# A change to a kernel

A Trainium2 kernel in Tile for eight cores. Each change is traced through the code before it is run; then its result is given, and at the end why.

## The inputs

From the reference program:

~~~python
kernel_name = 'mk_adaln_d1_jaxref_r8_71baa8'
_drawn_inputs = setup_float32
def setup_float32(seed: int=0):
    np.random.seed(seed)
    _w = jnp.asarray
    def _L0_attn_setup():
        import jax, jax.numpy as jnp
        import numpy as np
        HIDDEN = 256
        KEY = 256
        EPS = 1e-05
        key = jax.random.key(0)
        k1, k2, k3 = jax.random.split(key, 3)
        B, S = (4, 256)
        x = jax.random.normal(k1, (B, S, HIDDEN), dtype=jnp.float32)
        bq = 1.0 / np.sqrt(HIDDEN)
        qkv = jax.random.uniform(k2, (HIDDEN, KEY * 3), minval=-bq, maxval=bq, dtype=jnp.float32)
        bo = 1.0 / np.sqrt(KEY)
        o_proj = jax.random.uniform(k3, (KEY, HIDDEN), minval=-bo, maxval=bo, dtype=jnp.float32)
        gamma = jnp.ones((HIDDEN,), dtype=jnp.float32)
        beta = jnp.zeros((HIDDEN,), dtype=jnp.float32)
        return {'x': x, 'qkv': qkv, 'o_proj': o_proj, 'gamma': gamma, 'beta': beta}
    _L0_attn_in = _L0_attn_setup()
    def _L0_ffn_setup():
        import jax, jax.numpy as jnp
        import numpy as np
        TOP_K = 4
        key = jax.random.key(0)
        ks = jax.random.split(key, 8)
        B, S, D, E, H, HS = (2, 256, 256, 16, 128, 512)
        scaled = lambda k, shape, fan: jax.random.normal(k, shape, jnp.float32) * fan ** (-0.5)
        return {'x': jax.random.normal(ks[0], (B, S, D), jnp.float32), 'w_router': scaled(ks[1], (D, E), D), 'we1': scaled(ks[2], (E, D, H), D), 'we3': scaled(ks[3], (E, D, H), D), 'we2': scaled(ks[4], (E, H, D), H), 'ws1': scaled(ks[5], (D, HS), D), 'ws3': scaled(ks[6], (D, HS), D), 'ws2': scaled(ks[7], (HS, D), HS)}
    _L0_ffn_in = _L0_ffn_setup()
    _L0_c = _w((lambda *s: np.random.randn(*s).astype(np.float32) * 0.05)(2, 256))
    _L0_wmod = _w((lambda *s: np.random.randn(*s).astype(np.float32) * 0.05)(256, 6 * 256) * 256 ** (-0.5))
    _d = {'L0_attn_x': _L0_attn_in['x'], 'L0_attn_qkv': _L0_attn_in['qkv'], 'L0_attn_o_proj': _L0_attn_in['o_proj'], 'L0_attn_gamma': _L0_attn_in['gamma'], 'L0_attn_beta': _L0_attn_in['beta'], 'L0_ffn_w_router': _L0_ffn_in['w_router'], 'L0_ffn_we1': _L0_ffn_in['we1'], 'L0_ffn_we3': _L0_ffn_in['we3'], 'L0_ffn_we2': _L0_ffn_in['we2'], 'L0_ffn_ws1': _L0_ffn_in['ws1'], 'L0_ffn_ws3': _L0_ffn_in['ws3'], 'L0_ffn_ws2': _L0_ffn_in['ws2'], 'L0_c': _L0_c, 'L0_wmod': _L0_wmod}
    _x0 = _d['L0_attn_x']
    _d['L0_attn_x'] = jax.random.normal(jax.random.fold_in(jax.random.key(0), 1), (2, 1024, 256), dtype=_x0.dtype)
    del _x0
    return _d
def setup_float32(seed=0):
    import zlib
    import numpy as np
    out = dict(_drawn_inputs(seed))
    spreads = {'L0_attn_gamma': (1.0, 0.6), 'L0_attn_beta': (0.0, 0.8)}
    factors = {'L0_attn_qkv': 5.127,
     'L0_attn_o_proj': 5.288,
     'L0_ffn_w_router': 3.585,
     'L0_ffn_we1': 3.366,
     'L0_ffn_we3': 3.273,
     'L0_ffn_we2': 3.227,
     'L0_ffn_ws1': 7.321,
     'L0_ffn_ws3': 6.899,
     'L0_ffn_ws2': 6.845}
    for name, (base, spread) in spreads.items():
        noise = np.random.default_rng([zlib.crc32(name.encode()), seed]).standard_normal(out[name].shape)
        drawn = base * np.exp(spread * noise) if base else spread * noise
        out[name] = jnp.asarray(drawn.astype(out[name].dtype))
    for name, factor in factors.items():
        out[name] = (out[name] * factor).astype(out[name].dtype)
    return out
def setup_inputs():
    return {k: jnp.asarray(v).astype(jnp.bfloat16) for k, v in setup_float32(0).items()}
~~~

## The kernel

This version passes the check below.

~~~python
import ml_dtypes
import numpy as np
import concourse.bass as bass
from concourse import mybir
from concourse.libnrt import PhysicalAddress, get_dma_mask_from_physical, logical_to_physical_core_id
BF = mybir.dt.bfloat16
F16 = mybir.dt.float16
F32 = mybir.dt.float32
I32 = mybir.dt.int32
AF = mybir.ActivationFunctionType
ALU = mybir.AluOpType
AX = mybir.AxisListType
ENG = mybir.EngineType
NEG = -1e30
EPS = 1e-5
NARM = 512
def input_shard_spec():
    return {"L0_attn_x": ("core_a", None, None), "L0_c": ("core_a", None)}
def mask_table():
    t = np.zeros((4, 128, 512), np.float32)
    p = np.arange(128)
    for j in range(4):
        for m in range(4):
            ok = (j ^ m) <= j
            bad = (p[None, :] > p[:, None]) | ((p[None, :] == p[:, None]) & (not ok))
            t[j, :, 128 * m : 128 * m + 128] = np.where(bad, NEG, 0.0)
    return t.astype(ml_dtypes.bfloat16)
def phys_of(arm, rank):
    lg = arm.logical - arm.logical % 8 + rank
    return logical_to_physical_core_id(lg, arm.node_id_4, trn_type="TRN2")
def engines(src, dsts, n):
    free = 0xFFFF
    for d in dsts:
        free &= get_dma_mask_from_physical(src, d)
    mine = [e for e in range(16) if free >> e & 1][:n]
    assert len(mine) == n
    return sum(1 << e for e in mine)
class InOrder:
    def __init__(self, eng, link):
        self.eng, self.link, self.prev, self.on = eng, link, None, True
    def __getattr__(self, name):
        op = getattr(self.eng, name)
        def call(*args, **kw):
            inst = op(*args, **kw)
            if self.on:
                if self.prev is not None:
                    self.link(inst, self.prev, "written order")
                self.prev = inst
            return inst
        return call
def kernel(tc, ins, outs):
    nc = tc.nc
    out = outs[0]
    x = ins["L0_attn_x"]
    g, sy = nc.gpsimd, nc.sync
    mask_d = nc.inline_tensor(mask_table(), name="mask_tab")
    cw_d = [nc.dram_tensor(f"cw_dram{k}", [16, 128], BF) for k in range(2)]
    def dep(inst, on, cls, why):
        tc.add_manual_dep(inst.ins, on.ins.name, mybir.DependencyInfo(cls, mybir.DependencyReason.DATA), reason=why)
    def after(inst, on, why):
        dep(inst, on, mybir.DependencyClass.Sync, why)
    def behind(inst, on, why):
        dep(inst, on, mybir.DependencyClass.NoSync, why)
    v, s, t = InOrder(nc.vector, behind), InOrder(nc.scalar, behind), InOrder(nc.tensor, behind)
    p = InOrder(nc.gpsimd, behind)
    with (
        tc.sbuf_pool(name="sb", bufs=1) as sb,
        tc.sbuf_pool(name="wk", bufs=4) as wk,
        tc.psum_pool(name="ps", bufs=1) as pp,
    ):
        T = lambda shape, dt, name: sb.tile(shape, dt, name=name)
        B = lambda name, bank: pp.tile([128, 512], F32, name=name, tag=f"b{bank}", bufs=1)
        H = lambda name, bank, dt=F16: pp.tile([128, 1024], dt, name=name, tag=f"b{bank}", bufs=1)
        cT = T([128, 2], BF, "cT")
        s.dma_start(out=cT[:], in_=ins["L0_c"][0].rearrange("(k c) -> k c", c=2))
        xq = T([128, 2, 256], BF, "xq")
        xv = x[0].rearrange("(k p j) d -> j p k d", p=128, j=4)
        for arm in tc.SwitchCoreId([ENG.SP], n=128):
            sy.dma_start(out=xq[:], in_=xv[arm.logical % 4])
        s.preload_act_table_set("natural_log_exp_and_others")
        wmod = T([128, 2, 1536], BF, "wmod")
        wmv = ins["L0_wmod"].rearrange("(k c) n -> k c n", c=2)
        g.dma_start(out=wmod[:, :, 256:512], in_=wmv[:, :, 256:512])
        ident = T([128, 128], BF, "ident")
        qkv = T([128, 2, 768], BF, "qkv")
        qkv_v = ins["L0_attn_qkv"].rearrange("(c k) n -> k c n", c=2)
        sy.dma_start(out=wmod[:, :, 0:256], in_=wmv[:, :, 0:256])
        sy.dma_start(out=qkv[:, :, 0:512], in_=qkv_v[:, :, 0:512])
        gb_ = T([128, 2, 2], BF, "gb_")
        sy.dma_start(out=gb_[:, 0], in_=ins["L0_attn_gamma"].rearrange("(c k) -> k c", c=2))
        sy.dma_start(out=gb_[:, 1], in_=ins["L0_attn_beta"].rearrange("(c k) -> k c", c=2))
        sy.dma_start(out=qkv[:, :, 512:768], in_=qkv_v[:, :, 512:768])
        wo = T([128, 2, 256], BF, "wo")
        sy.dma_start(out=wo[:], in_=ins["L0_attn_o_proj"].rearrange("(c k) n -> k c n", c=2))
        sy.dma_start(out=wmod[:, :, 768:1536], in_=wmv[:, :, 768:1536])
        wr = T([128, 2, 16], BF, "wr")
        ws1 = T([128, 2, 512], BF, "ws1")
        ws3 = T([128, 2, 512], BF, "ws3")
        ws2 = T([128, 4, 256], BF, "ws2")
        w1 = T([128, 16, 2, 128], BF, "w1")
        w3 = T([128, 16, 2, 128], BF, "w3")
        w2 = T([128, 16, 256], BF, "w2")
        sy.dma_start(out=wr[:], in_=ins["L0_ffn_w_router"].rearrange("(k c) n -> k c n", c=2))
        frac = T([128, 128], BF, "frac")
        ones = T([128, 512], BF, "ones")
        v.memset(frac[:], 1.0 / 128.0)
        v.memset(ones[:], 1.0)
        fin = T([128, 8, 2, 256], BF, "fin")
        v.memset(fin[:, 1:5], 0.0)
        zT = T([128, 4, 2, 2, 128], F16, "zT")
        zn = T([128, 4, 2, 256], F16, "zn")
        eps = T([128, 1], F32, "eps")
        one = T([128, 1], F32, "one")
        lg = T([128, 2, 28], F32, "lg")
        half = T([128, 1], F32, "half")
        one32 = T([128, 128], F32, "one32")
        id16 = T([128, 128], F16, "id16")
        id32 = T([128, 128], F32, "id32")
        gbf = T([128, 2, 2], F32, "gbf")
        gk = T([128, 2], F32, "gk")
        wo16 = T([128, 2, 256], F16, "wo16")
        masks = T([128, 512], BF, "masks")
        g.affine_select(
            out=ident[:], in_=ones[:, 0:128], pattern=[[1, 128]], compare_op=ALU.is_equal, fill=0.0, base=0, channel_multiplier=-1,
        )
        g.memset(eps[:], EPS)
        g.memset(one[:], 1.0)
        g.memset(half[:], -0.5)
        g.memset(fin[:, 5:8], 0.0)
        pid = g.partition_id()
        g.dma_start(out=masks[:], in_=mask_d[bass.ds(pid % 4, 1)].rearrange("o p k -> (o p) k"))
        def warm(n, bank=7):
            wp = B("wp", bank)
            for _ in range(n):
                t.matmul(wp[:], lhsT=frac[:], rhs=ones[:], start=True, stop=True)
        with tc.collective(
            replica_groups=[list(range(8))], shared_outs=[zT[:, 1:4], zn[:, 1:4], fin[:, 1:8]], sems=6
        ) as cc:
            zsem, fsem = cc.sems[0:4], cc.sems[4:6]
            e1 = T([128, 2], F32, "e1")
            scT = T([128, 2], BF, "scT")
            st = T([128, 2, 6], F32, "st")
            mv = T([128, 2, 2], F32, "mv")
            rs = T([128, 2], F32, "rs")
            xm = T([128, 2, 256], F16, "xm")
            h = T([128, 2, 256], F16, "h")
            st2 = T([128, 2, 6], F32, "st2")
            mv2 = T([128, 2, 2], F32, "mv2")
            rs2 = T([128, 2], F32, "rs2")
            wT = T([128, 3, 2, 256], F16, "wT")
            mm = T([128, 2, 256], F16, "mm")
            bqv = T([128, 4], F16, "bqv")
            qb = T([128, 2], F32, "qb")
            bvo = T([128, 256], F32, "bvo")
            vg = T([128, 2, 256], F16, "vg")
            vo = T([128, 2, 256], F16, "vo")
            base = T([128, 2, 256], F32, "base")
            gab = T([128, 256], F32, "gab")
            gs = T([128, 256], F32, "gs")
            ga = T([128, 256], F32, "ga")
            sbc = T([128, 2, 2], F32, "sbc")
            gcol = T([128, 2, 2], F32, "gcol")
            gcs = T([128, 2, 2], F32, "gcs")
            diag = T([128, 4, 128], F32, "diag")
            rows = T([128, 2, 256], F32, "rows")
            gbm, rgb = rows[:, 0], rows[:, 1]
            def rstd(dst, var):
                s.activation(dst, var, AF.Ln, bias=eps[:])
                s.activation(dst, dst, AF.Exp, scale=-0.5)
            def modrow(ps, off, first=True):
                for c in range(2):
                    t.matmul(
                        ps[:, 0:256], lhsT=scT[:, c : c + 1].to_broadcast([128, 128]), rhs=wmod[:, c, off : off + 256],
                        start=first and c == 0, stop=c == 1,
                    )
            s.activation(e1[:], cT[:], AF.Exp, scale=-1.0)
            s.dma_start(out=wmod[:, :, 512:768], in_=wmv[:, :, 512:768])
            v.tensor_scalar(e1[:], e1[:], 1.0, None, op0=ALU.add)
            v.reciprocal(e1[:], e1[:])
            v.tensor_tensor(scT[:], e1[:], cT[:], op=ALU.mult)
            def w_transpose(w, bank):
                tp = H("wtp", bank, BF)
                tv = tp[:, 0:512].rearrange("p (b d) -> p b d", b=2)
                for b in range(2):
                    for c in range(2):
                        t.transpose(
                            tv[:, b, 128 * c : 128 * c + 128],
                            qkv[:, c, 256 * w + 128 * b : 256 * w + 128 * b + 128], ident[:],
                        )
                return lambda: s.activation(wT[:, w], tv, AF.Copy)
            c1, sa = B("c1", 0), B("sa", 1)
            t.matmul(c1[:, 0:256], lhsT=frac[:], rhs=ones[:, 0:256], start=True, stop=False)
            warm(4)
            modrow(c1, 256, first=False)
            modrow(sa, 0)
            wt0 = w_transpose(0, 2)
            wt1 = w_transpose(1, 3)
            for k in range(2):
                v.bn_stats(st[:, k], xq[:, k])
            for k in range(2):
                v.bn_aggr(mv[:, k], st[:, k])
            rstd(rs[:], mv[:, :, 1])
            p.tensor_copy(id16[:], ident[:])
            p.memset(one32[:], 1.0)
            p.memset(lg[:], NEG)
            p.tensor_copy(gbf[:], gb_[:])
            p.tensor_scalar(gk[:], gbf[:, 0], 1.0 / 16.0, None, op0=ALU.mult)
            for k in range(2):
                v.scalar_tensor_tensor(xm[:, k], xq[:, k], mv[:, k, 0:1], c1[:, 0:256], op0=ALU.subtract, op1=ALU.mult)
            def modulated(k):
                v.scalar_tensor_tensor(h[:, k], xm[:, k], rs[:, k : k + 1], sa[:, 0:256], op0=ALU.mult, op1=ALU.add)
            def normal(k):
                v.tensor_scalar(zn[:, 0, k], h[:, k], mv2[:, k, 0:1], rs2[:, k : k + 1], op0=ALU.subtract, op1=ALU.mult)
            def z_transpose(k):
                ztp = H("ztp", k)
                for c in range(2):
                    t.transpose(ztp[:, 128 * c : 128 * c + 128], zn[:, 0, k, 128 * c : 128 * c + 128], id16[:])
                return v.tensor_copy(zT[:, 0, k], ztp[:, 0:256].rearrange("p (c i) -> p c i", c=2))
            modulated(0)
            v.bn_stats(st2[:, 0], h[:, 0])
            v.bn_aggr(mv2[:, 0], st2[:, 0])
            wt0()
            wt1()
            p.tensor_copy(wo16[:], wo[:])
            p.tensor_copy(id32[:], ident[:])
            small = B("small", 6)
            bps, qbp, psb = small[:, 0:4], small[:, 4:6], small[:, 6:12]
            for i in range(2):
                for b in range(2):
                    for c in range(2):
                        t.matmul(
                            bps[:, 2 * i + b : 2 * i + b + 1],
                            lhsT=qkv[:, c, 512 * i + 128 * b : 512 * i + 128 * b + 128], rhs=gb_[:, 1, c : c + 1],
                            start=c == 0, stop=c == 1,
                        )
            wt2 = w_transpose(2, 4)
            psg = B("psg", 7)
            modrow(psg, 512)
            s.activation(bqv[:], bps, AF.Copy)
            rstd(rs2[:, 0:1], mv2[:, 0, 1:2])
            modulated(1)
            v.tensor_scalar(gs[:], psg[:, 0:256], 0.0, 0.5, op0=ALU.is_ge, op1=ALU.subtract)
            normal(0)
            v.bn_stats(st2[:, 1], h[:, 1])
            mps = []
            for c in range(2):
                mp = B("mp", 2 + c)
                for b in range(2):
                    t.matmul(mp[:, 0:256], lhsT=wT[:, 0, b, 128 * c : 128 * c + 128], rhs=wT[:, 1, b], start=b == 0, stop=b == 1)
                s.activation(mm[:, c], mp[:, 0:256], AF.Copy, scale=gbf[:, 0, c : c + 1])
                mps.append(mp)
            for c in range(2):
                for b in range(2):
                    t.matmul(
                        qbp[:, c : c + 1], lhsT=wT[:, 1, b, 128 * c : 128 * c + 128], rhs=bqv[:, b : b + 1],
                        start=b == 0, stop=b == 1,
                    )
            v.bn_aggr(mv2[:, 1], st2[:, 1])
            evacs = [z_transpose(0)]
            for i, off in enumerate((768, 1024, 1280)):
                for c_ in range(2):
                    for c in range(2):
                        cols = slice(off + 128 * c_, off + 128 * c_ + 128) if i == 2 else slice(off + c_, off + 256, 2)
                        t.matmul(
                            psb[:, 2 * i + c_ : 2 * i + c_ + 1], lhsT=wmod[:, c, cols], rhs=scT[:, c : c + 1],
                            start=c == 0, stop=c == 1,
                        )
            sps = [B("sp0", 5), B("sp1", 1), B("sp2", 0)]
            t.matmul(sps[0][:], lhsT=ident[:], rhs=masks[:], start=True, stop=False)
            v.tensor_tensor(qb[:], qbp, gk[:], op=ALU.mult)
            wt2()
            rstd(rs2[:, 1:2], mv2[:, 1, 1:2])
            qT = T([128, 2, 256], F16, "qT")
            def q_rows(k):
                ks = slice(128 * k, 128 * k + 128)
                qps = []
                for c in range(2):
                    qp = B("qp", 2 + c)
                    for d in range(2):
                        t.matmul(qp[:, 0:128], lhsT=mm[:, d, 128 * c : 128 * c + 128], rhs=zT[:, 0, k, d], start=d == 0, stop=d == 1)
                    qps.append(qp)
                s.activation(qT[:, 0, ks], qps[0][:, 0:128], AF.Identity, bias=qb[:, 0:1], scale=gk[:, 0:1])
                return v.tensor_scalar(qT[:, 1, ks], qps[1][:, 0:128], gk[:, 1:2], qb[:, 1:2], op0=ALU.mult, op1=ALU.add)
            normal(1)
            q_rows(0)
            vp = B("vp", 4)
            vpv = vp[:].rearrange("p (c e) -> p c e", c=2)
            for c in range(2):
                for b in range(2):
                    t.matmul(vpv[:, c], lhsT=wT[:, 2, b, 128 * c : 128 * c + 128], rhs=wo16[:, b], start=b == 0, stop=b == 1)
            evacs.append(z_transpose(1))
            s.activation(gcs[:, 0], psb[:, 4:6], AF.Abs, scale=1.6)
            v.tensor_scalar(gcs[:, 1], psb[:, 4:6], 0.0, 0.5, op0=ALU.is_ge, op1=ALU.subtract)
            v.scalar_tensor_tensor(gcol[:, 0], gcs[:, 0], 0.4, gcs[:, 1], op0=ALU.max, op1=ALU.mult)
            v.reciprocal(gcol[:, 1], gcol[:, 0])
            s.activation(gab[:], psg[:, 0:256], AF.Abs, scale=2.0)
            for c in range(2):
                s.activation(vg[:, c], vpv[:, c], AF.Copy, scale=gbf[:, 0, c : c + 1])
            for arm in tc.SwitchCoreId([ENG.Pool], n=NARM):
                r = arm.logical % 8
                me = arm.pa.phys
                to = [phys_of(arm, r ^ m) for m in range(1, 4)]
                for i, (buf, k) in enumerate(((zT, 0), (zT, 1), (zn, 0), (zn, 1))):
                    dsts = []
                    for m in range(1, 4):
                        pa = PhysicalAddress.from_phys(to[m - 1])
                        dsts.append(bass.Dst(buf[:, m, k], rid=pa.rid, pnc=pa.pnc, write_sem=zsem[i].sem))
                    cc.remote_dma_fused(
                        [bass.RemoteDMATransfer(dma_engine_mask=engines(me, to, 16), srcs=[buf[:, 0, k]], dsts=dsts)]
                    )
            for i, (buf, k) in enumerate(((zT, 0), (zT, 1), (zn, 0), (zn, 1))):
                cc.wait_inc(zsem[i], 48, acquire=[buf[:, 1:4, k]])
            def weights(o, i):
                after(sy.dma_start(out=o, in_=i), evacs[1], "weights behind the exchange")
            weights(ws1[:], ins["L0_ffn_ws1"].rearrange("(k c) n -> k c n", c=2))
            weights(ws3[:], ins["L0_ffn_ws3"].rearrange("(k c) n -> k c n", c=2))
            for q in range(2):
                es = slice(8 * q, 8 * q + 8)
                for w, nm in ((w1, "L0_ffn_we1"), (w3, "L0_ffn_we3")):
                    weights(w[:, es], ins[nm][es].rearrange("e (k c) h -> k e c h", c=2))
            weights(ws2[:], ins["L0_ffn_ws2"].rearrange("(n p) d -> p n d", p=128))
            weights(w2[:], ins["L0_ffn_we2"].rearrange("e h d -> h e d"))
            def own_scores(idx, qt, kh):
                for c in range(2):
                    t.matmul(
                        sps[idx][:, 0:128], lhsT=qT[:, c, 128 * qt : 128 * qt + 128], rhs=zT[:, 0, kh, c],
                        start=qt != kh and c == 0, stop=False,
                    )
            own_scores(0, 0, 0)
            bvp = psg[:, 256:512]
            for b in range(2):
                t.matmul(bvp, lhsT=bqv[:, 2 + b : 3 + b].to_broadcast([128, 128]), rhs=wo16[:, b], start=b == 0, stop=b == 1)
            ahead = q_rows(1)
            v.scalar_tensor_tensor(ga[:], gab[:], 0.5, gs[:], op0=ALU.max, op1=ALU.mult)
            s.activation(bvo[:], bvp, AF.Copy)
            after(
                p.tensor_tensor(
                    diag[:], id32[:].unsqueeze(1).to_broadcast([128, 4, 128]),
                    gcol[:].rearrange("p w c -> p (w c)").unsqueeze(2).to_broadcast([128, 4, 128]), op=ALU.mult,
                ), ahead, "behind the exchange",
            )
            for c in range(2):
                p.tensor_tensor(vo[:, c], vg[:, c], ga[:], op=ALU.mult)
            def bases(k):
                p.tensor_tensor(base[:, k], h[:, k], bvo[:], op=ALU.add)
                p.tensor_tensor(base[:, k], base[:, k], ga[:], op=ALU.mult)
                p.tensor_tensor(base[:, k], base[:, k], xq[:, k], op=ALU.add)
            nmx = T([128, 4], F32, "nmx")
            sm = T([128, 3], F32, "sm")
            rsum = T([128, 2], F32, "rsum")
            pn = T([128, 3, 4, 128], F16, "pn")
            pT = T([128, 3, 4, 128], F16, "pT")
            x1 = T([128, 2, 256], F32, "x1")
            x1g = T([128, 2, 256], F16, "x1g")
            st3 = T([128, 2, 6], F32, "st3")
            mv3 = T([128, 2, 2], F32, "mv3")
            rs3 = T([128, 2], F32, "rs3")
            oT = T([128, 2, 2, 128], F16, "oT")
            xh = T([128, 2, 256], F16, "xh")
            h2 = T([128, 2, 2, 128], BF, "h2")
            ss = T([128, 1], F32, "ss")
            def scores(idx, qt, kh):
                for c in range(2):
                    t.matmul(
                        sps[idx][:, 128:512].rearrange("p (m i) -> p m i", m=3), lhsT=qT[:, c, 128 * qt : 128 * qt + 128],
                        rhs=zT[:, 1:4, kh, c], start=False, stop=c == 1,
                    )
            def row_max(idx):
                v.reduce_max(nmx[:, idx : idx + 1], sps[idx][:], axis=AX.X, negate=True)
            def exps(idx, bias):
                s.activation(pn[:, idx].rearrange("p m i -> p (m i)"), sps[idx][:], AF.Exp, bias=bias, accum_out=sm[:, idx : idx + 1])
            def p_tr(idx, bank):
                tp = H("ptp", bank)
                for m in range(4):
                    t.transpose(tp[:, 128 * m : 128 * m + 128], pn[:, idx, m], id16[:])
                return lambda: v.tensor_copy(pT[:, idx].rearrange("p m i -> p (m i)"), tp[:, 0:512])
            def pv(op, parts, first, last):
                n = 8 * len(parts)
                i = 0
                for idx, kh in parts:
                    for c in range(2):
                        for m in range(4):
                            t.matmul(
                                op[:, 128 * c : 128 * c + 128], lhsT=zn[:, m, kh, 128 * c : 128 * c + 128], rhs=pT[:, idx, m],
                                start=first and i == 0, stop=last and i == n - 1,
                            )
                            i += 1
            def o_copy(op, k):
                v.tensor_copy(oT[:, k].rearrange("p c i -> p (c i)"), op[:, 0:256])
            def proj(k, bank):
                pr = B("pr", bank)
                for c in range(2):
                    t.matmul(pr[:, 0:256], lhsT=oT[:, k, c], rhs=vo[:, c], start=c == 0, stop=c == 1)
                v.scalar_tensor_tensor(x1[:, k], pr[:, 0:256], rsum[:, k : k + 1], base[:, k], op0=ALU.mult, op1=ALU.add)
            def ln2(k):
                hp = H("hp", 0)
                for c in range(2):
                    t.transpose(hp[:, 128 * c : 128 * c + 128], xh[:, k, c:256:2], id16[:])
                v.tensor_scalar(h2[:, k, 0], hp[:, 0:128], sbc[:, 1, 0:1], sbc[:, 0, 0:1], op0=ALU.mult, op1=ALU.add)
                v.tensor_scalar(h2[:, k, 1], hp[:, 128:256], sbc[:, 1, 1:2], sbc[:, 0, 1:2], op0=ALU.mult, op1=ALU.add)
            scores(0, 0, 0)
            bases(0)
            bases(1)
            t.matmul(sps[2][:], lhsT=ident[:], rhs=masks[:], start=True, stop=False)
            own_scores(1, 1, 0)
            scores(1, 1, 0)
            own_scores(2, 1, 1)
            scores(2, 1, 1)
            gp = B("gp", 4)
            t.matmul(gp[:], lhsT=one32[:], rhs=diag[:].rearrange("p w i -> p (w i)"), start=True, stop=True)
            for i in range(3):
                row_max(i)
            v.tensor_tensor(nmx[:, 3:4], nmx[:, 1:2], nmx[:, 2:3], op=ALU.min)
            exps(0, nmx[:, 0:1])
            p_tr(0, 3)()
            s.activation(sbc[:, 0], psb[:, 0:2], AF.Copy)
            s.activation(sbc[:, 1], psb[:, 2:4], AF.Identity, bias=one[:])
            exps(1, nmx[:, 3:4])
            exps(2, nmx[:, 3:4])
            s.activation(rows[:].rearrange("p w d -> p (w d)"), gp[:], AF.Copy)
            op0 = B("op0", 2)
            pv(op0, [(0, 0)], True, True)
            v.reciprocal(rsum[:, 0:1], sm[:, 0:1])
            o_copy(op0, 0)
            p_tr(1, 7)()
            proj(0, 4)
            v.bn_stats(st3[:, 0], x1[:, 0])
            v.bn_aggr(mv3[:, 0], st3[:, 0])
            rstd(rs3[:, 0:1], mv3[:, 0, 1:2])
            s.preload_act_table_set("silu_and_others")
            p_tr(2, 3)()
            op1 = B("op1", 1)
            pv(op1, [(1, 0)], True, False)
            v.tensor_tensor(ss[:], sm[:, 1:2], sm[:, 2:3], op=ALU.add)
            v.reciprocal(rsum[:, 1:2], ss[:])
            v.tensor_scalar(xh[:, 0], x1[:, 0], mv3[:, 0, 0:1], rs3[:, 0:1], op0=ALU.subtract, op1=ALU.mult)
            pv(op1, [(2, 1)], False, True)
            ln2(0)
            o_copy(op1, 1)
            def second_rows():
                v.bn_stats(st3[:, 1], x1[:, 1])
                yield
                v.bn_aggr(mv3[:, 1], st3[:, 1])
                yield
                p.tensor_scalar(rs3[:, 1:2], mv3[:, 1, 1:2], EPS, None, op0=ALU.add)
                p.tensor_tensor(rs3[:, 1:2], rs3[:, 1:2], half[:], op=ALU.pow)
                yield
                yield
                v.tensor_scalar(xh[:, 1], x1[:, 1], mv3[:, 1, 0:1], rs3[:, 1:2], op0=ALU.subtract, op1=ALU.mult)
            lr = T([128, 2, 20], F32, "lr")
            ex = T([128, 2, 24], F32, "ex")
            pick = T([128, 2, 16], F32, "pick")
            en = T([128, 2, 24], F32, "en")
            cs = T([128, 2], F32, "cs")
            cwb = T([128, 2, 16], BF, "cwb")
            cwT = T([16, 2, 128], BF, "cwT")
            cwe = T([128, 2, 16, 128], BF, "cwe")
            gt = T([128, 2, 5, 512], BF, "gt")
            def router(k):
                rp = B("rp", 0)
                for c in range(2):
                    t.matmul(rp[:, 0:16], lhsT=h2[:, k, c], rhs=wr[:, c], start=c == 0, stop=c == 1)
                v.tensor_scalar(lg[:, k, 0:16], rp[:, 0:16], 0.5, None, op0=ALU.mult)
                yield
                v.max(lg[:, k, 20:28], lg[:, k, 0:16])
                yield
                s.activation(ex[:, k], lg[:, k, 0:24], AF.Tanh, bias=lg[:, k, 20:21], scale=-1.0)
                v.memset(lg[:, k, 24:28], NEG)
                yield
                v.match_replace(lr[:, k], lg[:, k, 20:28], lg[:, k, 0:20], 2 * NEG)
                yield
                v.tensor_tensor(pick[:, k], lg[:, k, 0:16], lr[:, k, 0:16], op=ALU.is_gt)
                yield
                v.tensor_scalar(en[:, k], ex[:, k], 1.0, None, op0=ALU.add)
                yield
                v.reciprocal(en[:, k], en[:, k])
                yield
                v.scalar_tensor_tensor(en[:, k], ex[:, k], 1.0, en[:, k], op0=ALU.subtract, op1=ALU.mult)
                yield
                v.reduce_sum(cs[:, k : k + 1], en[:, k, 20:24], axis=AX.X)
                yield
                v.reciprocal(cs[:, k : k + 1], cs[:, k : k + 1])
                yield
                v.scalar_tensor_tensor(cwb[:, k], en[:, k, 0:16], cs[:, k : k + 1], pick[:, k], op0=ALU.mult, op1=ALU.mult)
                yield
            def spread(k):
                ctp = H("ctp", 5, BF)
                t.transpose(ctp[0:16, 0:128], cwb[:, k], ident[:])
                v.tensor_copy(cwT[:, k], ctp[0:16, 0:128])
                sy.dma_start(out=cw_d[k][:, :], in_=cwT[:, k])
                return sy.dma_start(
                    out=cwe[:, k].rearrange("p e i -> p (e i)"),
                    in_=cw_d[k][:, :].rearrange("e i -> (e i)").unsqueeze(0).to_broadcast([128, 2048]),
                )
            def up(k, blk, by_act=False, mid=None):
                pair = ((2, 3), (6, 7), (1, 4))[(5 * k + blk) % 3]
                ap_, bp_ = B("ap_", pair[0]), B("bp_", pair[1])
                for ps, sw, ew in ((ap_, ws1, w1), (bp_, ws3, w3)):
                    if mid and ps is bp_:
                        mid()
                    for o in range(4):
                        e = 4 * (blk - 1) + o
                        for c in range(2):
                            lw = sw[:, c, 128 * o : 128 * o + 128] if blk == 0 else ew[:, e, c]
                            t.matmul(ps[:, 128 * o : 128 * o + 128], lhsT=lw, rhs=h2[:, k, c], start=c == 0, stop=c == 1)
                sl = wk.tile([128, 512], BF, name="sl", tag="sl", bufs=6)
                s.activation(sl[:], ap_[:], AF.Silu)
                share = 1.0 if blk else 0.25
                if by_act:
                    bl = wk.tile([128, 512], BF, name="bl", tag="bl", bufs=6)
                    s.activation(bl[:], bp_[:], AF.Copy, scale=share)
                    return lambda: v.tensor_tensor(gt[:, k, blk], bl[:], sl[:], op=ALU.mult)
                return lambda: v.scalar_tensor_tensor(gt[:, k, blk], bp_[:], share, sl[:], op0=ALU.mult, op1=ALU.mult)
            accs = []
            def weigh(k, blk):
                v.tensor_tensor(
                    gt[:, k, blk], gt[:, k, blk],
                    cwe[:, k, 4 * blk - 4 : 4 * blk].rearrange("p e i -> p (e i)"), op=ALU.mult,
                )
            def down(k, blk):
                for o in range(4):
                    w = ws2[:, o] if blk == 0 else w2[:, 4 * (blk - 1) + o]
                    t.matmul(accs[k][:, 0:256], lhsT=gt[:, k, blk, 128 * o : 128 * o + 128], rhs=w, start=blk == 0 and o == 0, stop=False)
                if blk == 4:
                    t.matmul(accs[k][:, 0:256], lhsT=id16[:], rhs=x1g[:, k], start=False, stop=True)
            def send(k):
                v.tensor_tensor(fin[:, 0, k], accs[k][:, 0:256], gbm, op=ALU.mult)
                for arm in tc.SwitchCoreId([ENG.Pool], n=NARM):
                    r = arm.logical % 8
                    me = arm.pa.phys
                    if r:
                        dst = phys_of(arm, 0)
                        pa = PhysicalAddress.from_phys(dst)
                        cc.remote_dma(
                            fin[:, r, k], fin[:, 0, k], remote_sem=fsem[k], pid=pa.pnc, routing_id=pa.rid,
                            dma_engine_mask=engines(me, [dst], 8),
                        )
                    else:
                        cc.wait_inc(fsem[k], 56, acquire=[fin[:, 1:8, k]])
            ov = out.rearrange("b (k p j) d -> p b k j d", p=128, j=4)
            def store(k):
                for b, q in ((0, sy), (1, nc.scalar)):
                    behind(q.dma_start(out=ov[:, b, k], in_=fin[:, 4 * b : 4 * b + 4, k]), cast[1], "order on the queue")
            def weave(*chains):
                chains = list(chains)
                while chains:
                    chains = [c for c in chains if next(c, 0) is None]
            cast = []
            first = router(0)
            for _ in range(3):
                next(first)
            proj(1, 4)
            prods = [up(0, 0, True)]
            weave(second_rows(), first)
            prods.append(up(0, 1, True))
            prods.append(up(0, 2, True))
            ln2(1)
            second = router(1)
            def turn():
                cast.append(spread(0))
                for _ in range(3):
                    next(second)
            prods.append(up(0, 3, True, turn))
            weave(second)
            for k in range(2):
                p.tensor_tensor(x1g[:, k], x1[:, k], rgb, op=ALU.mult)
            prods.append(up(0, 4, True))
            for prod in prods:
                prod()
            for blk in range(5):
                up(1, blk, mid=(lambda: cast.append(spread(1))) if blk == 1 else None)()
                if blk > 2:
                    weigh(0, 2 * blk - 5)
                    weigh(0, 2 * blk - 4)
            accs += [B("acc0", 5), B("acc1", 0)]
            down(0, 0)
            down(1, 0)
            for blk in range(1, 5):
                down(0, blk)
                weigh(1, blk)
            send(0)
            for blk in range(1, 5):
                down(1, blk)
            store(0)
            send(1)
            store(1)
~~~

## The check

Each version is built for the chip and then run in the instruction-level simulator with its race detector on. The run must end, and the outputs must be finite and agree with the reference within bounds. A version can fail by a data race, a semaphore race, a deadlock, NaN or inf, wrong values, a read of memory that it has not written, or a refusal by the build. The simulator fills memory that was never written with NaN and refuses most reads of bytes that still belong to an earlier tile. Tile gives a tile its slot at its first write; tiles of one tag take their slots in the order in which the code first writes them, while other ready work may be reordered; a deadlock over slots is found when the kernel is built.

## Change 1, to the kernel above

~~~diff
--- before.py
+++ after.py
@@ -151,10 +151,9 @@
             mm = T([128, 2, 256], F16, "mm")
             bqv = T([128, 4], F16, "bqv")
             qb = T([128, 2], F32, "qb")
-            bvo = T([128, 256], F32, "bvo")
-            vg = T([128, 2, 256], F16, "vg")
             vo = T([128, 2, 256], F16, "vo")
-            base = T([128, 2, 256], F32, "base")
+            wog = T([128, 2, 256], F16, "wog")
+            hg = T([128, 2, 256], F16, "hg")
             gab = T([128, 256], F32, "gab")
             gs = T([128, 256], F32, "gs")
             ga = T([128, 256], F32, "ga")
@@ -267,9 +266,11 @@
                         )
             sps = [B("sp0", 5), B("sp1", 1), B("sp2", 0)]
             t.matmul(sps[0][:], lhsT=ident[:], rhs=masks[:], start=True, stop=False)
+            t.matmul(sps[2][:], lhsT=ident[:], rhs=masks[:], start=True, stop=False)
             v.tensor_tensor(qb[:], qbp, gk[:], op=ALU.mult)
-            wt2()
+            s.activation(gab[:], psg[:, 0:256], AF.Abs, scale=2.0)
             rstd(rs2[:, 1:2], mv2[:, 1, 1:2])
+            v.scalar_tensor_tensor(ga[:], gab[:], 0.5, gs[:], op0=ALU.max, op1=ALU.mult)
             qT = T([128, 2, 256], F16, "qT")
             def q_rows(k):
                 ks = slice(128 * k, 128 * k + 128)
@@ -283,33 +284,31 @@
                 return v.tensor_scalar(qT[:, 1, ks], qps[1][:, 0:128], gk[:, 1:2], qb[:, 1:2], op0=ALU.mult, op1=ALU.add)
             normal(1)
             q_rows(0)
-            vp = B("vp", 4)
-            vpv = vp[:].rearrange("p (c e) -> p c e", c=2)
-            for c in range(2):
-                for b in range(2):
-                    t.matmul(vpv[:, c], lhsT=wT[:, 2, b, 128 * c : 128 * c + 128], rhs=wo16[:, b], start=b == 0, stop=b == 1)
+            wt2()
             evacs.append(z_transpose(1))
             s.activation(gcs[:, 0], psb[:, 4:6], AF.Abs, scale=1.6)
             v.tensor_scalar(gcs[:, 1], psb[:, 4:6], 0.0, 0.5, op0=ALU.is_ge, op1=ALU.subtract)
             v.scalar_tensor_tensor(gcol[:, 0], gcs[:, 0], 0.4, gcs[:, 1], op0=ALU.max, op1=ALU.mult)
             v.reciprocal(gcol[:, 1], gcol[:, 0])
-            s.activation(gab[:], psg[:, 0:256], AF.Abs, scale=2.0)
+            def exchange(k):
+                for arm in tc.SwitchCoreId([ENG.Pool], n=NARM):
+                    r = arm.logical % 8
+                    me = arm.pa.phys
+                    to = [phys_of(arm, r ^ m) for m in range(1, 4)]
+                    for i, buf in enumerate((zT, zn)):
+                        dsts = []
+                        for m in range(1, 4):
+                            pa = PhysicalAddress.from_phys(to[m - 1])
+                            dsts.append(bass.Dst(buf[:, m, k], rid=pa.rid, pnc=pa.pnc, write_sem=zsem[2 * k + i].sem))
+                        cc.remote_dma_fused(
+                            [bass.RemoteDMATransfer(dma_engine_mask=engines(me, to, 16), srcs=[buf[:, 0, k]], dsts=dsts)]
+                        )
+                for i, buf in enumerate((zT, zn)):
+                    cc.wait_inc(zsem[2 * k + i], 48, acquire=[buf[:, 1:4, k]])
+            exchange(0)
             for c in range(2):
-                s.activation(vg[:, c], vpv[:, c], AF.Copy, scale=gbf[:, 0, c : c + 1])
-            for arm in tc.SwitchCoreId([ENG.Pool], n=NARM):
-                r = arm.logical % 8
-                me = arm.pa.phys
-                to = [phys_of(arm, r ^ m) for m in range(1, 4)]
-                for i, (buf, k) in enumerate(((zT, 0), (zT, 1), (zn, 0), (zn, 1))):
-                    dsts = []
-                    for m in range(1, 4):
-                        pa = PhysicalAddress.from_phys(to[m - 1])
-                        dsts.append(bass.Dst(buf[:, m, k], rid=pa.rid, pnc=pa.pnc, write_sem=zsem[i].sem))
-                    cc.remote_dma_fused(
-                        [bass.RemoteDMATransfer(dma_engine_mask=engines(me, to, 16), srcs=[buf[:, 0, k]], dsts=dsts)]
-                    )
-            for i, (buf, k) in enumerate(((zT, 0), (zT, 1), (zn, 0), (zn, 1))):
-                cc.wait_inc(zsem[i], 48, acquire=[buf[:, 1:4, k]])
+                p.tensor_tensor(wog[:, c], wo16[:, c], ga[:], op=ALU.mult)
+            exchange(1)
             def weights(o, i):
                 after(sy.dma_start(out=o, in_=i), evacs[1], "weights behind the exchange")
             weights(ws1[:], ins["L0_ffn_ws1"].rearrange("(k c) n -> k c n", c=2))
@@ -326,25 +325,6 @@
                         sps[idx][:, 0:128], lhsT=qT[:, c, 128 * qt : 128 * qt + 128], rhs=zT[:, 0, kh, c],
                         start=qt != kh and c == 0, stop=False,
                     )
-            own_scores(0, 0, 0)
-            bvp = psg[:, 256:512]
-            for b in range(2):
-                t.matmul(bvp, lhsT=bqv[:, 2 + b : 3 + b].to_broadcast([128, 128]), rhs=wo16[:, b], start=b == 0, stop=b == 1)
-            ahead = q_rows(1)
-            v.scalar_tensor_tensor(ga[:], gab[:], 0.5, gs[:], op0=ALU.max, op1=ALU.mult)
-            s.activation(bvo[:], bvp, AF.Copy)
-            after(
-                p.tensor_tensor(
-                    diag[:], id32[:].unsqueeze(1).to_broadcast([128, 4, 128]),
-                    gcol[:].rearrange("p w c -> p (w c)").unsqueeze(2).to_broadcast([128, 4, 128]), op=ALU.mult,
-                ), ahead, "behind the exchange",
-            )
-            for c in range(2):
-                p.tensor_tensor(vo[:, c], vg[:, c], ga[:], op=ALU.mult)
-            def bases(k):
-                p.tensor_tensor(base[:, k], h[:, k], bvo[:], op=ALU.add)
-                p.tensor_tensor(base[:, k], base[:, k], ga[:], op=ALU.mult)
-                p.tensor_tensor(base[:, k], base[:, k], xq[:, k], op=ALU.add)
             nmx = T([128, 4], F32, "nmx")
             sm = T([128, 3], F32, "sm")
             rsum = T([128, 2], F32, "rsum")
@@ -398,37 +378,60 @@
                     t.transpose(hp[:, 128 * c : 128 * c + 128], xh[:, k, c:256:2], id16[:])
                 v.tensor_scalar(h2[:, k, 0], hp[:, 0:128], sbc[:, 1, 0:1], sbc[:, 0, 0:1], op0=ALU.mult, op1=ALU.add)
                 v.tensor_scalar(h2[:, k, 1], hp[:, 128:256], sbc[:, 1, 1:2], sbc[:, 0, 1:2], op0=ALU.mult, op1=ALU.add)
+            own_scores(0, 0, 0)
             scores(0, 0, 0)
-            bases(0)
-            bases(1)
-            t.matmul(sps[2][:], lhsT=ident[:], rhs=masks[:], start=True, stop=False)
+            row_max(0)
+            ahead = q_rows(1)
+            vp = B("vp", 4)
+            vpv = vp[:].rearrange("p (c e) -> p c e", c=2)
+            for c in range(2):
+                for b in range(2):
+                    t.matmul(vpv[:, c], lhsT=wT[:, 2, b, 128 * c : 128 * c + 128], rhs=wog[:, b], start=b == 0, stop=b == 1)
             own_scores(1, 1, 0)
             scores(1, 1, 0)
+            row_max(1)
+            exps(0, nmx[:, 0:1])
+            for k in range(2):
+                after(p.tensor_tensor(hg[:, k], h[:, k], ga[:], op=ALU.mult), ahead, "behind the exchange")
+            p.tensor_tensor(
+                diag[:], id32[:].unsqueeze(1).to_broadcast([128, 4, 128]),
+                gcol[:].rearrange("p w c -> p (w c)").unsqueeze(2).to_broadcast([128, 4, 128]), op=ALU.mult,
+            )
             own_scores(2, 1, 1)
             scores(2, 1, 1)
-            gp = B("gp", 4)
-            t.matmul(gp[:], lhsT=one32[:], rhs=diag[:].rearrange("p w i -> p (w i)"), start=True, stop=True)
-            for i in range(3):
-                row_max(i)
+            p_tr(0, 3)()
+            row_max(2)
+            base = T([128, 2, 256], F32, "base")
+            def base_rows(k, bank):
+                bs = B("bs", bank)
+                t.matmul(bs[:, 0:256], lhsT=ident[:], rhs=xq[:, k], start=True, stop=False)
+                t.matmul(bs[:, 0:256], lhsT=id16[:], rhs=hg[:, k], start=False, stop=False)
+                for b in range(2):
+                    t.matmul(bs[:, 0:256], lhsT=bqv[:, 2 + b : 3 + b].to_broadcast([128, 128]), rhs=wog[:, b], start=False, stop=b == 1)
+                return lambda: s.activation(base[:, k], bs[:, 0:256], AF.Copy)
+            base0 = base_rows(0, 7)
             v.tensor_tensor(nmx[:, 3:4], nmx[:, 1:2], nmx[:, 2:3], op=ALU.min)
-            exps(0, nmx[:, 0:1])
-            p_tr(0, 3)()
             s.activation(sbc[:, 0], psb[:, 0:2], AF.Copy)
             s.activation(sbc[:, 1], psb[:, 2:4], AF.Identity, bias=one[:])
+            for c in range(2):
+                s.activation(vo[:, c], vpv[:, c], AF.Copy, scale=gbf[:, 0, c : c + 1])
+            base0()
             exps(1, nmx[:, 3:4])
             exps(2, nmx[:, 3:4])
-            s.activation(rows[:].rearrange("p w d -> p (w d)"), gp[:], AF.Copy)
             op0 = B("op0", 2)
             pv(op0, [(0, 0)], True, True)
+            base_rows(1, 6)()
             v.reciprocal(rsum[:, 0:1], sm[:, 0:1])
             o_copy(op0, 0)
-            p_tr(1, 7)()
+            p_tr(1, 5)()
             proj(0, 4)
             v.bn_stats(st3[:, 0], x1[:, 0])
             v.bn_aggr(mv3[:, 0], st3[:, 0])
             rstd(rs3[:, 0:1], mv3[:, 0, 1:2])
             s.preload_act_table_set("silu_and_others")
             p_tr(2, 3)()
+            gp = B("gp", 7)
+            t.matmul(gp[:], lhsT=one32[:], rhs=diag[:].rearrange("p w i -> p (w i)"), start=True, stop=True)
             op1 = B("op1", 1)
             pv(op1, [(1, 0)], True, False)
             v.tensor_tensor(ss[:], sm[:, 1:2], sm[:, 2:3], op=ALU.add)
@@ -493,7 +496,7 @@
                     in_=cw_d[k][:, :].rearrange("e i -> (e i)").unsqueeze(0).to_broadcast([128, 2048]),
                 )
             def up(k, blk, by_act=False, mid=None):
-                pair = ((2, 3), (6, 7), (1, 4))[(5 * k + blk) % 3]
+                pair = ((2, 3), (6, 4), (1, 7))[(5 * k + blk) % 3]
                 ap_, bp_ = B("ap_", pair[0]), B("bp_", pair[1])
                 for ps, sw, ew in ((ap_, ws1, w1), (bp_, ws3, w3)):
                     if mid and ps is bp_:
@@ -546,10 +549,11 @@
                 while chains:
                     chains = [c for c in chains if next(c, 0) is None]
             cast = []
+            s.activation(rows[:].rearrange("p w d -> p (w d)"), gp[:], AF.Copy)
             first = router(0)
             for _ in range(3):
                 next(first)
-            proj(1, 4)
+            proj(1, 5)
             prods = [up(0, 0, True)]
             weave(second_rows(), first)
             prods.append(up(0, 1, True))
@@ -565,10 +569,13 @@
             for k in range(2):
                 p.tensor_tensor(x1g[:, k], x1[:, k], rgb, op=ALU.mult)
             prods.append(up(0, 4, True))
+            last = up(1, 0)
+            cast.append(spread(1))
             for prod in prods:
                 prod()
-            for blk in range(5):
-                up(1, blk, mid=(lambda: cast.append(spread(1))) if blk == 1 else None)()
+            last()
+            for blk in range(1, 5):
+                up(1, blk)()
                 if blk > 2:
                     weigh(0, 2 * blk - 5)
                     weigh(0, 2 * blk - 4)
~~~

### Trace

1. Hunks in order.
- Tiles: `bvo`, `vg` and the early `base` go; `wog` and `hg` come, [128, 2, 256] F16. `base` returns later at the same size.
- `sps[2]`'s mask matmul (bank 0) moves up beside `sps[0]`'s. `gab` and `ga` move up. `wt2()` and the `vp` matmuls (bank 4) move down.
- The single exchange becomes `exchange(0)`, two `wog` products, `exchange(1)`; semaphores are `zsem[2 * k + i]`.
- `bvp`, `bases` and the old `vo` products go. `base_rows` builds the base in PSUM banks 7 and 6; `hg`, `diag`, `vo`, `row_max` and `exps` are reordered.
- `p_tr(1)` goes to bank 5, `gp` to 7, `proj(1)` to 5. The `up` pairs become (2,3), (6,4), (1,7). The `rows` copy moves after the `silu` preload.
- `up(1, 0)` and `spread(1)` move ahead of the `prods`.

2. Is the new algebra equal? The old base is `(h + bvo) * ga + xq`. The new one sums `ident.T @ xq`, `id16.T @ hg` with `hg = h * ga`, and `bqv` broadcast against `wog`. `modrow` broadcasts `scT` over the stationary columns, so every partition of `psg`, hence of `ga`, holds one identical row. So `wog[:, c] = wo16[:, c] * ga` scales output columns, and `bqv @ wog` equals `bvo * ga`. For `vo`, `wT[:,2] @ wog` scaled per partition by `gbf[:, 0, c]` equals the old `vg * ga`. The values agree up to F16 rounding of `wog` and `hg`, whose relative size is about 5e-4.

3. Who writes the moved reads? `gab` reads `psg[:, 0:256]`, written by `modrow(psg, 512)` before it. `ga` reads `gab` (ScalarE, just issued) and `gs` (VectorE, earlier). `wog` reads `wo16` (Pool copy) and `ga`. `hg` reads `h[:, k]`, both halves finished by `modulated(1)`. `vp` reads `wT[:, 2]` after `wt2()`. No name is read ahead of its writer, and no `bvo`, `vg` or `bases` use survives in the printed code.

4. Is `sps[2]` safe so early? Bank 0 holds `c1`, `ztp(0)`, then `sp2`. `c1`'s last readers are the two `xm` products. `ztp(0)` is read by the copy in `evacs[0]`, before the mask matmul in written order; that matmul waits for it and nothing before the copy waits on the mask. `z_transpose(1)` uses bank 1, so it leaves bank 0 alone. The mask sets bits over 512 columns. `own_scores(2, 1, 1)` has `start=qt != kh and c == 0`, which is False, and `scores` never starts, so the mask is accumulated onto. The Trainium skill's PSUM page has `first_mm` clear only its own bank and quadrants, and no other tile lives in bank 0 until `exps(2)`.

5. Bank 1: `sa`, `ztp(1)`, `sp1`, `op1`, then `up`. `sp1` is declared before `ztp(1)` but first written at `own_scores(1, 1, 0)`, after it. `ztp(1)`'s reader is `evacs[1]`. No cycle.

6. Bank 7: `wp`, `psg`, `bs(0)`, `gp`, then `bp_`. `psg`'s readers are `gs` and `gab`, both early. `bs(0)` is read by `base0()`, queued on ScalarE ahead of `exps(1)`. TensorE's `gp` matmul follows `p_tr(2)`, which needs `exps(2)`, after `base0()`. `gp` is read by the `rows` copy, which precedes the router's Tanh and every `up` activation. `up(0, 2)` writes bank 7 later, so it waits on an earlier ScalarE instruction.

7. Bank 6: `small`, `bs(1)`, then `ap_`. Could `bs(1)` overwrite live `psb`? Its readers are both `gcs` operations and the two `sbc` activations. The `sbc` pair is queued on ScalarE before `exps(1)`, while `base_rows(1, 6)` comes after `pv(op0)`; TensorE waits on already issued work. `base_rows(1, 6)()` then queues its copy after `exps(2)`, which needs no later TensorE work.

8. Banks 4, 5, 3, 2. Bank 4: `wtp`, `vp`, `pr(0)`, then `bp_` of blk 1. `vp` is read by the `vo` activations, which `proj(0)` needs anyway. Bank 5: `sp0` (last reader `exps(0)`), `ptp(1)`, `pr(1)`, `ctp(0)`, `ctp(1)`, `acc0`; each is copied out before the next writer. Bank 3: `qp` of `q_rows(1)` is read by `ahead`, then `ptp(0)`, `ptp(2)`. Bank 2: `qp`, read by the `qT` activation, then `op0`.

9. Do the in-order chains close a loop in the scores section? TensorE: own0, scores0, q_rows1, vp, own1, scores1, own2, scores2, p_tr0, base0, pv. VectorE: max0, `ahead`, max1, copy of ptp0, max2, min. ScalarE: qT, exps0, sbc, vo, base0, exps1, exps2. `p_tr(0)` needs `exps(0)`, needing max0 and scores0. `row_max(2)` follows the ptp0 copy, which needs only `exps(0)` and TensorE work already issued. `exps(1)` needs the min, needing max2. All edges go backward in written order.

10. Exchange. k=0 gives semaphores 0 and 1, k=1 gives 2 and 3, each used once. Three senders raise each by 16, reaching 48, the value in `cc.wait_inc(zsem[2 * k + i], 48, ...)`. Each acquire names the same buffer and k as its transfer. Could Pool sit in the first wait and starve a peer? Every core sends k=0 before waiting for k=0, from `zT[:, 0, 0]` and `zn[:, 0, 0]`, which need no received data. k=1 then needs `normal(1)` and `z_transpose(1)`, likewise local. In-flight k=0 reads and later k=1 writes of the buffers are disjoint.

11. Pool afterwards: `hg` waits `ahead`, which follows `row_max(0)` and hence the arrival of `zT` of k=0. That arrival is not behind `hg`, since `hg` becomes ready only after it. `vp` waits `wog`, which may sit behind the k=0 wait; harmless. `diag` follows `hg`; `gp` waits for it. Pool touches only SBUF in `wog`, `hg` and `diag`, as the ban on PSUM requires.

12. Accumulation in `bs`: the first matmul starts, the next three do not, all on columns 0:256 of one bank with nothing between. Operands pair BF with BF and F16 with F16.

13. Tail: the `up` sequence is (2,3), (6,4), (1,7), (2,3), (6,4), then k=1: (1,7), (2,3), (6,4), (1,7), (2,3). k=0 is emptied by ScalarE alone. `up(1, 0)` takes the sixth `sl` slot of `bufs=6`; the seventh comes after `prods` frees the first. Its bank 7 is read by `last()`, ahead of `up(1, 3)`. `spread(1)` needs `cwb[:, 1]`, finished by `weave(second)`, and `cast[1]` is appended after `cast[0]`.

14. Space: `bvo` and `vg` free 1024 + 1024 bytes per partition; `wog` and `hg` take 1024 each, so there is no growth.

15. Nothing found leads to a failure. The riskiest new access is `bs(1)` over `small` in bank 6, closed by the `sbc` activations standing before `exps(1)` on ScalarE. The remaining doubt is the body of `cc`, which is not printed. The forecast is a pass.

Verdict before the run: it passes the check (chance of passing: 87 in 100).

### Result

The version passed the check.

## Why change 1 passed

A near version was refused by the build:

~~~text
AssertionError: scalar_tensor_tensor: in0 and in1 cannot both be in PSUM; an instruction reads at most one non-scalar input from PSUM (copy one to SBUF first)
~~~

From that version to this one (the hunks that bear on the fault; 3 others are left out):

~~~diff
--- before.py
+++ after.py
@@ -372,5 +372,5 @@
                 for c in range(2):
                     t.matmul(pr[:, 0:256], lhsT=oT[:, k, c], rhs=vo[:, c], start=c == 0, stop=c == 1)
-                v.scalar_tensor_tensor(x1[:, k], pr[:, 0:256], rsum[:, k : k + 1], bsp[:, 256 * k : 256 * k + 256], op0=ALU.mult, op1=ALU.add)
+                v.scalar_tensor_tensor(x1[:, k], pr[:, 0:256], rsum[:, k : k + 1], base[:, k], op0=ALU.mult, op1=ALU.add)
             def ln2(k):
                 hp = H("hp", 0)
@@ -399,25 +402,24 @@
             p_tr(0, 3)()
             row_max(2)
+            base = T([128, 2, 256], F32, "base")
+            def base_rows(k, bank):
+                bs = B("bs", bank)
+                t.matmul(bs[:, 0:256], lhsT=ident[:], rhs=xq[:, k], start=True, stop=False)
+                t.matmul(bs[:, 0:256], lhsT=id16[:], rhs=hg[:, k], start=False, stop=False)
+                for b in range(2):
+                    t.matmul(bs[:, 0:256], lhsT=bqv[:, 2 + b : 3 + b].to_broadcast([128, 128]), rhs=wog[:, b], start=False, stop=b == 1)
+                return lambda: s.activation(base[:, k], bs[:, 0:256], AF.Copy)
+            base0 = base_rows(0, 7)
             v.tensor_tensor(nmx[:, 3:4], nmx[:, 1:2], nmx[:, 2:3], op=ALU.min)
-            vp = B("vp", 4)
-            vpv = vp[:].rearrange("p (c e) -> p c e", c=2)
-            for c in range(2):
-                for b in range(2):
-                    t.matmul(vpv[:, c], lhsT=wT[:, 2, b, 128 * c : 128 * c + 128], rhs=wog[:, b], start=b == 0, stop=b == 1)
             s.activation(sbc[:, 0], psb[:, 0:2], AF.Copy)
             s.activation(sbc[:, 1], psb[:, 2:4], AF.Identity, bias=one[:])
             for c in range(2):
                 s.activation(vo[:, c], vpv[:, c], AF.Copy, scale=gbf[:, 0, c : c + 1])
+            base0()
             exps(1, nmx[:, 3:4])
             exps(2, nmx[:, 3:4])
             op0 = B("op0", 2)
             pv(op0, [(0, 0)], True, True)
-            bsp = B("bsp", 7)
-            for k in range(2):
-                base = bsp[:, 256 * k : 256 * k + 256]
-                t.matmul(base, lhsT=ident[:], rhs=xq[:, k], start=True, stop=False)
-                t.matmul(base, lhsT=id16[:], rhs=hg[:, k], start=False, stop=False)
-                for b in range(2):
-                    t.matmul(base, lhsT=bqv[:, 2 + b : 3 + b].to_broadcast([128, 128]), rhs=wog[:, b], start=False, stop=b == 1)
+            base_rows(1, 6)()
             v.reciprocal(rsum[:, 0:1], sm[:, 0:1])
             o_copy(op0, 0)
~~~

The place most easily broken is the last operand of `proj`. Change 1 builds the residual base by matmuls, so it first exists in PSUM, while `pr[:, 0:256]` in the same VectorE instruction is PSUM too. The near version passed `bsp[:, 256 * k : 256 * k + 256]`, where `bsp = B("bsp", 7)` is a PSUM tile. The build refused: "in0 and in1 cannot both be in PSUM". The message names the instruction kind; `proj` is the changed line that fits it.

Here `base_rows` ends in `s.activation(base[:, k], bs[:, 0:256], AF.Copy)`, and `base = T([128, 2, 256], F32, "base")` comes from the SBUF pool. `proj` then reads one PSUM tensor, `pr`; `rsum` is a scalar in SBUF.

The rule comes from the message, and the Trainium skill's PSUM page agrees: a VectorE instruction takes at most one tensor input from PSUM, and on trn2 a second reads as zeros with no error. So an unrefused near version would likely drop the base on a chip (not run).

The written order keeps bank 6 sound: `base_rows(1, 6)()` takes the bank of `small` after both `sbc` activations, the last `psb` readers, are queued.

The trace in hindsight. The forecast was right. Steps 4 to 9 decided the bank reuse; the recounted banks, `up` pairs and bytes hold. The operand rule behind the near refusal was never tested: step 12 checks only the matmul operands of `bs`, and no step asks which memory `proj` reads.

Step 11 is false where it says of `wog` that it "may sit behind the k=0 wait". `cc.wait_inc` executes nothing and holds no engine by default; later accesses to `zT[:, 1:4, 0]` and `zn[:, 1:4, 0]` wait for 48, and `wog` touches neither. Step 10's question "Could Pool sit in the first wait" rests on the same guess; its answer, no starving, stands.

Step 15 left the unprinted `cc` body open; the pass settles that for the simulator only.

To carry over. When a change moves an elementwise sum into PSUM matmuls, check the memory of every tensor input of the VectorE instructions that consume it, including lines the change leaves alone: at most one may be in PSUM.
